# A change to a kernel

A Trainium2 kernel in raw Bass. Each change is traced through the code before it is run; then its result is given, and at the end why.

## The inputs

From the reference program:

~~~python
kernel_name = 'mk_adaln_d1_jaxref_r4_9c84b6'
~~~

The reference program's inputs, by name, type and shape:

~~~text
L0_attn_X: float32 [4, 512, 512]
L0_attn_W_in: float32 [1536, 512]
L0_attn_b_in: float32 [1536]
L0_attn_W_out: float32 [512, 512]
L0_attn_b_out: float32 [512]
L0_ffn_gate_w: float32 [64, 512]
L0_ffn_gu_w: float32 [64, 256, 512]
L0_ffn_dp_w: float32 [64, 512, 128]
L0_ffn_sh_gate_w: float32 [128, 512]
L0_ffn_sh_up_w: float32 [128, 512]
L0_ffn_sh_down_w: float32 [512, 128]
L0_ffn_sh_gate1_w: float32 [1, 512]
L0_c: float32 [4, 512]
L0_wmod: float32 [512, 3072]
~~~

## The kernel

This version passes the check below. Parts that the changes do not touch are left out, as marked.

~~~python
from contextlib import ExitStack
import numpy as np
import concourse.bass as bass
from concourse import mybir
ALU = mybir.AluOpType
ACT = mybir.ActivationFunctionType
F32 = mybir.dt.float32
BF16 = mybir.dt.bfloat16
I32 = mybir.dt.int32
U32 = mybir.dt.uint32
P = 128
BATCH = 4
SEQ = 512
D = 512
KC = D // P
TPB = SEQ // P
TOKENS = BATCH * SEQ
TILES = TOKENS // P
ROT = D // 2
HALF = ROT // 2
EXPERTS = 64
TOPK = 8
INNER = 128
EV = EXPERTS + 1
GU = 2 * INNER
WROW = KC * GU + D
WSLOTS = 4
SLOT_COLS = TOKENS // P
PAIRS = TOKENS * TOPK
XW = D + EXPERTS
EXPERT_TILES = TOKENS * TOPK // P + EXPERTS
PLAN = EXPERT_TILES + 8
# ... lines 33 to 38 stand in the diff
BACK = 5
SOON = 2
FIRST_SUMS = 2 * BACK
EARLY = 2
LATE = TOPK - EARLY
BY_PE = 4
NMOD = 6
LN_EPS = 1e-5
NEG = -3.0e38
ROOT_GUESS = 1.8348545e-20
C_ID, C_TRI, C_TRI65, C_FLAT = 0, 128, 256, 256 + EV
CONSTS = C_FLAT + PLAN
PICKS = [(7, 6, 5), (4, 3), (2, 1), (0,)]
PARTS = [(1, 4), (4, 6), (6, 8), (8, 27), (27, 46), (46, EXPERTS + 1)]
PART_OF_TILE = [0, 0, 0, 1, 1, 2, 2, 5]
class Tally:
    def __init__(self, sem, start=0):
        self.sem, self.start, self.n = sem, start, 0
    def mark(self, ins):
        ins.then_inc(self.sem, 1)
        self.n += 1
        return self.start + self.n
def build(nc, x_in, w_in, b_col, b_row, w_out, b_out, gates, experts, c_t, w_mod, tables, rope_rows,
          rope_cols, out):
    slots = nc.dram_tensor("slot_table", [P * EXPERTS * SLOT_COLS, 1], I32)
    h2_rows = nc.dram_tensor("h2_rows", [TOKENS, XW], F32)
    y_rows = nc.dram_tensor("y_rows", [PAIRS, D], F32)
    h2t_kept = nc.dram_tensor("h2t_kept", [P, KC * SEQ], F32)
    mod_rows = nc.dram_tensor("mod_rows", [BATCH, NMOD * D], F32)
    ctx = ExitStack()
    with ctx:
        def sb(name, shape, dt=F32):
            return ctx.enter_context(nc.sbuf_tensor(name, shape, dt))
        def sem(name):
            return ctx.enter_context(nc.semaphore(name))
        x = sb("x", [P, TILES * D])
        front = sb("front", [P, KC * NMOD * D])
        region = [front[:, i * KC * D:(i + 1) * KC * D] for i in range(NMOD)]
        wmod = [region[i].rearrange("p (k d) -> p k d", k=KC) for i in (0, 3, 4, 1, 2, 5)]
        hT = region[0].rearrange("p (k s) -> p k s", k=KC)
        qT = region[1].rearrange("p (k s) -> p k s", k=KC)
        woa = region[2].rearrange("p (k s) -> p k s", k=KC)
        kv = region[3].rearrange("p (i d) -> p i d", i=TPB)
        kb, vb, rope_t, res_t = (region[4][:, i * D:(i + 1) * D] for i in range(4))
        rope_q = [region[5][:, D:2 * D], region[5][:, 2 * D:3 * D]]
        shared_w = sb("shared_w", [P, WROW])
# ... lines 85 to 87 left out
        wqkv = sb("wqkv", [P, KC * 3 * D])
        win = wqkv[:, :].rearrange("p (k e) -> p k e", k=KC)
        down_w = [region[5][:, 3 * D:4 * D]]
# ... lines 91 to 105 left out
        ident = const[:, C_ID:C_ID + P]
# ... lines 107 to 110 left out
        pair = sb("pair", [P, TILES, TOPK], I32)
        first_row = sb("first_row", [P, EXPERTS], I32)
# ... lines 113 to 118 left out
        mean_var = sb("mean_var", [P, TILES, 2])
        rstd = sb("rstd", [P, TILES])
        shift = sb("shift", [P, TILES])
        std = sb("std", [P, TILES])
# ... lines 123 to 130 left out
        asum = sb("asum", [P, KC])
        logit = sb("logit", [P, TPB, EV])
        topv = sb("topv", [P, TPB, TOPK])
        ntop = sb("ntop", [P, TPB])
        replaced = sb("replaced", [P, TPB, EXPERTS])
        mask = sb("mask", [P, TPB, EV], BF16)
        seen = sb("seen", [P, TPB + 1, EV], BF16)
        etop = sb("etop", [P, TPB, EXPERTS])
        wtok = sb("wtok", [P, TPB, EXPERTS])
        esum = sb("esum", [P, TPB])
        esh = sb("esh", [P, TPB])
        rsum = sb("rsum", [P, TPB])
        sh1 = sb("sh1", [P, TPB])
        gate_sh = sb("gate_sh", [P, TILES])
        rank_i = sb("rank_i", [P, TPB, EXPERTS], I32)
        rank_c = sb("rank_c", [P, TPB, EXPERTS], I32)
        key = sb("key", [P, TPB, EXPERTS])
        ktop = sb("ktop", [P, TILES, TOPK])
        spot = sb("spot", [P, TPB, TOPK], I32)
        spot_p = sb("spot_p", [P, TPB, TOPK], I32)
        spot_c = sb("spot_c", [P, TPB, TOPK], I32)
        place = [sb(f"place{i}", [P, TPB, TOPK], I32) for i in range(2)]
        arow = region[5][0:1, 0:D]
        count_f = sb("count_f", [EV, 1])
        count_i = sb("count_i", [EV, 1], I32)
        tiles_i = sb("tiles_i", [EV, 1], I32)
        tiles_f = sb("tiles_f", [EV, 1])
        col_step = sb("col_step", [EV, 1])
        cum = sb("cum", [EV, 1])
        past = sb("past", [EV, PLAN])
        plan_f = sb("plan_f", [1, 2, PLAN])
        plan = sb("plan", [1, 2, PLAN], I32)
        cum_i = sb("cum_i", [1, EV], I32)
        rounds_f = sb("rounds_f", [1, 1])
        rounds_i = sb("rounds_i", [1, 1], I32)
        xg = [front[:, i * XW:(i + 1) * XW] for i in range(ROUND)]
        gid = sb("gid", [P, ROUND], I32)
# ... lines 168 to 174 stand in the diff
        back_half = [[(wqkv if h[0] >= 20 else front)[:, (h[0] % 20) * D:(h[0] % 20 + LATE // 2) * D]
                      .rearrange("p (k d) -> p k d", k=LATE // 2) for h in halves] for halves in back_at]
        back = [[half[:, k, :] for half in halves for k in range(LATE // 2)] for halves in back_half]
        early = ([wo[:, i, :] for i in range(4)] + [xn[:, i, :] for i in range(4)] + [h2[:, i, :] for i in range(4)]
                 + [rows_a[:, i, :] for i in range(3)] + [rows_b[:, i, :] for i in range(2)] + [bias_kv[:, i, :] for i in range(2)]
                 + [r[:, 2 * i:2 * i + 2, :].rearrange("p a c -> p (a c)") for r in (kcos, ksin) for i in range(2)]
                 + [qcos[:, :], qsin[:, :], shared_act[:, :], shared_inter[:, :]]
                 + [shared_w[:, i * D:(i + 1) * D] for i in range(3)] + [region[5][:, i * D:(i + 1) * D] for i in (2, 3)])
        early = [early[k * TILES:(k + 1) * TILES] for k in range(EARLY)]
        assert all(len(e) == TILES for e in early)
        modr = [h2[0:BATCH, 0:3, :], h2T[0:BATCH, 0:3, :]]
        bout_r = h2[0:BATCH, 3, :]
        first = [h2T[0:BATCH, 3, :], shared_inter[0:BATCH, :]]
        mod_t = [shared_w[0:BATCH, i * D:(i + 1) * D] for i in range(3)]
# ... lines 189 to 194 stand in the diff
        s_wmod_part = [sem(f"s_wmod0_{k}") for k in range(KC)]
        s_wmod = [sem(f"s_wmod{i}") for i in range(NMOD)]
        s_x0 = sem("s_x0")
        s_x1 = sem("s_x1")
        s_xrest = sem("s_xrest")
        s_win = [sem("s_win_q"), sem("s_win_k"), sem("s_win_v")]
        s_att = sem("s_att")
        s_late = sem("s_late")
        s_modw = sem("s_modw")
        s_rows_a = sem("s_rows_a")
        s_rows_b = sem("s_rows_b")
        s_rows_g = sem("s_rows_g")
        s_prefill = sem("s_prefill")
        s_h2w = sem("s_h2w")
        s_kept = sem("s_kept")
        s_again = sem("s_again")
        s_scat = [sem("s_scat0"), sem("s_scat1")]
        s_scat_last = [sem(f"s_scat_last{i}") for i in range(len(PICKS))]
        s_tbl = [sem(f"s_tbl{i}") for i in range(len(PARTS))]
        s_fill = sem("s_fill")
        s_silu = sem("s_silu")
        s_mod = sem("s_mod")
        s_modv = sem("s_modv")
        s_modT = sem("s_modT")
        s_modr = sem("s_modr")
        s_first = sem("s_first")
        s_cst = sem("s_cst")
        s_v = sem("s_v")
        s_vl = sem("s_vl")
        s_va = sem("s_va")
        s_vb = sem("s_vb")
        s_vq = sem("s_vq")
        s_vc = sem("s_vc")
        s_vd = sem("s_vd")
        s_mv = sem("s_mv")
        s_xn = sem("s_xn")
        s_pres = sem("s_pres")
# ... lines 232 to 257 left out
        s_sht = sem("s_sht")
# ... lines 259 to 286 left out
        s_xT = sem("s_xT")
        s_G = sem("s_G")
        s_sl = sem("s_sl")
        s_in = sem("s_in")
        s_I = sem("s_I")
        s_iT = sem("s_iT")
        s_d = sem("s_d")
# ... lines 294 to 307 left out
        x_tiles = x[:, :].rearrange("p (g d) -> p g d", g=TILES)
# ... lines 309 to 311 left out
        def x_at(g):
            return x[:, bass.ds(g * D, D)]
# ... lines 314 to 317 left out
        FIRST_TURN = (3, 5, 6, 7)
# ... lines 319 to 325 left out
        HT = TPB // 2
# ... lines 327 to 333 left out
        def rounds_used(eng):
            return eng.value_load(rounds_i[0:1, 0:1], min_val=0, max_val=ROUNDS - 1) + 1
        block = ctx.enter_context(nc.Block())
        @block.sync
        def _(sp):
# ... lines 339 to 383 left out
            sp.dma_start(slots[:, :].rearrange("(p c) w -> p (c w)", p=P), tbl[:, 0:EXPERTS * SLOT_COLS]).then_inc(s_prefill, 16)
# ... lines 385 to 405 left out
            def load_w(e):
                slot = (e & (WSLOTS - 1)) * WROW
                sp.dma_start(wqkv[:, bass.ds(slot, WROW)], experts[bass.ds(e, 1)].rearrange("o p w -> (o p) w")).then_inc(s_w, 16)
# ... lines 409 to 433 left out
            def next_w(e):
                done = sp.value_load(cum_i[0:1, bass.ds(e - WSLOTS, 1)], min_val=1, max_val=EXPERT_TILES)
                sp.wait_ge(s_d, done)
# ... lines 437 to 440 left out
            def all_landed(e):
                tiles = sp.value_load(cum_i[0:1, e:e + 1], min_val=e, max_val=EXPERT_TILES)
# ... lines 443 to 445 left out
            def read_early(k, groups):
                all_landed(EXPERTS - (TOPK - 1 - k))
# ... lines 448 to 451 left out
            with sp.Fori(WSLOTS + 1, EXPERTS - 3) as e:
                next_w(e)
            for e in range(EXPERTS - 3, EV):
                next_w(e)
                n = e - (EXPERTS - 3)
                read_early(n // 2, range(TILES // 2 * (n % 2), TILES // 2 * (n % 2 + 1)))
            all_landed(EXPERTS - LATE // 2)
            for g in range(3):
                read_back(g, 1)
            for g in range(3, BACK):
                done = sp.value_load(cum_i[0:1, EXPERTS - BACK + g:EXPERTS - BACK + g + 1], min_val=1, max_val=EXPERT_TILES)
                sp.wait_ge(s_d, done)
# ... lines 464 to 469 left out
            sp.wait_ge(s_w, 16 * EXPERTS)
            for g in range(BACK, BACK + SOON):
                refill_second(g)
            used = rounds_used(sp)
            for landed in s_sc:
                sp.wait_ge(landed, used * (16 * ROUND // YBUFS))
# ... lines 476 to 480 left out
            for g in range(TILES):
                if g + BACK < TILES:
# ... lines 483 to 488 left out
            sp.wait_ge(s_out, 16 * TILES)
        @block.gpsimd
        def _(pool):
            pool.iota(tbl[:, :], pattern=[[0, DUMMY_COL + 1]], base=PAIRS, channel_multiplier=0).then_inc(s_fill, 1)
            pool.iota(pair[:, :, :], pattern=[[P * TOPK, TILES], [1, TOPK]], base=0, channel_multiplier=TOPK).then_inc(s_fill, 1)
            pool.iota(first_row[:, :], pattern=[[TOKENS, EXPERTS]], base=0, channel_multiplier=0).then_inc(s_fill, 1)
            def put_pair(b, i, k, done):
                pool.indirect_dma_start(
                    out=slots[:, :], out_offset=bass.IndirectOffsetOnAxis(ap=place[b % 2][:, i, k:k + 1], axis=0),
# ... lines 498 to 519 left out
            def gather(t, s):
                if not (isinstance(t, int) and t < ROUND):
# ... lines 522 to 524 left out
                pool.indirect_dma_start(
                    out=xg[s], out_offset=None, in_=h2_rows[:, :],
                    in_offset=bass.IndirectOffsetOnAxis(ap=gid[:, s:s + 1], axis=0),
                    bounds_check=TOKENS - 1, oob_is_err=False).then_inc(s_xg[s], 16)
            def put_rows(t, s):
# ... lines 530 to 532 left out
                pool.indirect_dma_start(
                    out=y_rows[:, :], out_offset=bass.IndirectOffsetOnAxis(ap=sid[:, s:s + 1], axis=0),
# ... lines 535 to 559 left out
            used = rounds_used(pool)
            with pool.Fori(1, ROUNDS) as r:
                with pool.If(r < used):
                    round_pool(r)
            for n in range(AHEAD):
                pool.wait_ge(s_xg[n], used * 16 + 16)
            for k in range(EARLY):
                pool.wait_ge(s_early[k], 16 * TILES)
            for g in range(FIRST_SUMS, TILES):
                pool.tensor_tensor(early[0][g], early[0][g], early[1][g], ALU.add).then_inc(s_pool_sum, 1)
        @block.scalar
        def _(sc):
            sc.wait_ge(s_cT, 16)
            sc.activation(silu_c[:, :], cT[:, :], ACT.Silu).then_inc(s_silu, 1)
# ... lines 574 to 653 left out
            def shared_silu(b):
# ... lines 655 to 658 left out
                sc.activation(act_of[b], bank[gate_banks[b]][:, :], ACT.Silu).then_inc(s_shs, 1)
            norm1(0)
            turned_h(0)
            key_norms(0)
            take_q(0, range(0, 3))
            norm1(1)
            take_q(0, range(3, KC))
            turned_h(1)
            for b in range(BATCH):
                if b + 1 < BATCH:
                    norm2(b)
                    key_norms(b + 1, range(0, 1))
                    turned_h2(b, range(0, 2))
                    key_norms(b + 1, range(1, 2))
                    turned_h2(b, range(2, KC))
                    exponents(b)
                    key_norms(b + 1, range(2, TPB))
                    take_q(b + 1, range(0, 3))
                    if b + 2 < BATCH:
                        norm1(b + 2)
                    take_q(b + 1, range(3, KC))
                else:
                    norm2_half(b, 0)
                    turned_h2_half(b, 0)
                    norm2_half(b, 1)
                    turned_h2_half(b, 1)
                    exponents(b)
                if b + 2 < BATCH:
                    turned_h(b + 2, range(0, 2))
                if b == 0:
                    shared_silu(0)
                if b + 2 < BATCH:
                    turned_h(b + 2, range(2, KC))
            for b in range(1, BATCH):
                shared_silu(b)
            def take_x(t, s):
                sc.wait_ge(s_T, t + 1)
                if not (isinstance(t, int) and t < 4):
                    sc.wait_ge(s_G, t - 3)
# ... lines 698 to 706 stand in the diff
                    sc.wait_ge(s_in, t - ROUND + 1)
                    sc.wait_ge(s_sc[s % YBUFS], 16 * (ROUND // YBUFS) * r + 16 * (s // YBUFS - 1))
                e = ((col >> (SLOT_COLS.bit_length() - 1)) + (EXPERTS - 1)) & (EXPERTS - 1)
                sc.activation(wgt[:, s:s + 1], xg[s][:, bass.ds(e + D, 1)], ACT.Copy).then_inc(s_wgt, 1)
# ... lines 711 to 717 stand in the diff
                        sc.wait_ge(s_tbl[PART_OF_TILE[s]], 16)
                    else:
                        for i in range(3, len(PARTS)):
# ... lines 721 to 728 stand in the diff
            with sc.Fori(1, ROUNDS) as r:
                with sc.If(r < used):
                    round_act(r)
        @block.vector
        def _(ve):
            def step(t, ins):
                ve.wait_ge(t.sem, t.mark(ins))
            t0 = Tally(s_v)
            ve.memset(ones_bf[:, :], 1.0).then_inc(s_cst, 1)
            ve.memset(ones1[:, :], 1.0).then_inc(s_cst, 1)
            ve.memset(mask[:, :, 0:1], 1.0).then_inc(s_cst, 1)
            ve.memset(seen[:, TPB, :], 0.0).then_inc(s_cst, 1)
            def one_over_root(t, n, to, last, cols=slice(0, TPB)):
                step(t, ve.tensor_scalar(to.bitcast(I32), var[:, n, cols].bitcast(I32), 1, 0x7fffffff,
                                         ALU.logical_shift_right, ALU.bitwise_xor))
                step(t, ve.tensor_scalar(to, to, ROOT_GUESS, None, ALU.mult))
                for i in range(3):
                    step(t, ve.scalar_tensor_tensor(out=corr[:, n, cols], in0=to, scalar=-0.5, in1=to, op0=ALU.mult, op1=ALU.mult))
                    step(t, ve.tensor_tensor(corr[:, n, cols], corr[:, n, cols], var[:, n, cols], ALU.mult))
                    done = ve.scalar_tensor_tensor(out=to, in0=corr[:, n, cols], scalar=1.5, in1=to, op0=ALU.add, op1=ALU.mult)
                    if last is None or i < 2:
                        step(t, done)
                    else:
                        done.then_inc(last, 1)
            def stats1(b):
                t = Tally(s_vl, (2 * TPB + 13) * b)
                at = slice(b * TPB, (b + 1) * TPB)
                if b:
                    ve.wait_ge(s_mv, b)
                for i in range(TPB):
                    a = t.mark(ve.bn_stats(stats[:, i, :], x_at(b * TPB + i)))
                for i in range(TPB):
                    ve.wait_ge(s_vl, a - TPB + 1 + i)
                    apart(ve)
                    c = t.mark(ve.bn_aggr(mean_var[:, b * TPB + i, :], stats[:, i, :]))
                ve.wait_ge(s_vl, c)
                step(t, ve.tensor_scalar(var[:, 0, :], mean_var[:, at, 1], LN_EPS, None, ALU.add))
# ... lines 766 to 875 left out
            def places(b):
# ... lines 877 to 882 left out
                step(t, ve.tensor_tensor(rank_c[:, :, :], rank_i[:, :, :],
                                         first_row[:, :].unsqueeze(1).to_broadcast([P, TPB, EXPERTS]), ALU.bitwise_or))
# ... lines 885 to 894 left out
            def weights(b):
# ... lines 896 to 905 left out
                ve.tensor_tensor(wtok[:, :, :], wtok[:, :, :], rsum[:, :].unsqueeze(2).to_broadcast([P, TPB, EXPERTS]),
# ... lines 907 to 956 left out
            def places_half(b, j, t):
# ... lines 958 to 965 left out
                step(t, ve.tensor_tensor(rank_c[:, at, :], rank_i[:, at, :],
                                         first_row[:, :].unsqueeze(1).to_broadcast([P, HT, EXPERTS]), ALU.bitwise_or))
# ... lines 968 to 1002 left out
            def scale_down(b):
                ve.wait_ge(s_rows_g, 16 * BATCH)
                ve.wait_ge(s_shw, 16)
                ve.tensor_tensor(down_w[b], shared_w[:, KC * GU:WROW], rows_g[:, b, :], ALU.mult).then_inc(s_dw, 1)
            def shared_sum(b, tiles=range(TPB)):
                for i in tiles:
                    g = b * TPB + i
                    ve.wait_ge(s_shd, g + 1)
                    ve.scalar_tensor_tensor(out=x_at(g), in0=bank[down_banks[b][i]][:, :], scalar=gate_sh[:, g:g + 1],
                                            in1=x_at(g), op0=ALU.mult, op1=ALU.add).then_inc(s_sht, 1)
            def tokens(t, n):
                col = ve.value_load(plan[0:1, 0, bass.ds(t, 1)], min_val=0, max_val=DUMMY_COL)
                if not (isinstance(t, int) and t < ROUND):
                    ve.wait_ge(s_T, t - ROUND + 1)
                ve.tensor_scalar(gid[:, n:n + 1], tbl[:, bass.ds(col, 1)], TOPK.bit_length() - 1, None,
# ... lines 1018 to 1039 left out
            for b in range(BATCH):
# ... lines 1041 to 1066 left out
                else:
# ... lines 1068 to 1078 left out
                        choose_half(b, j, tc)
                        places_half(b, j, td)
                    finish_h2(ve, b)
                    weights(b)
                    ve.wait_ge(s_cnt, 1)
                    step(t0, ve.tensor_copy(count_i[:, :], bank[6][0:EV, 0:1]))
                    step(t0, ve.tensor_scalar(count_f[:, :], count_i[:, :], float(P - 1), None, ALU.add))
                    step(t0, ve.tensor_copy(count_i[:, :], count_f[:, :]))
                    step(t0, ve.tensor_scalar(tiles_i[:, :], count_i[:, :], 7, None, ALU.logical_shift_right))
                    step(t0, ve.tensor_copy(tiles_f[:, :], tiles_i[:, :]))
                    step(t0, ve.tensor_scalar(tiles_f[:, :], tiles_f[:, :], 1.0, None, ALU.max))
                    step(t0, ve.memset(tiles_f[0:1, :], 0.0))
                    step(t0, ve.tensor_scalar(col_step[:, :], tiles_f[:, :], -1.0, float(SLOT_COLS), ALU.mult, ALU.add))
                    ve.tensor_copy(tiles_f[:, :], tiles_f[:, :]).then_inc(s_ntile, 1)
                    ve.wait_ge(s_cum, 1)
                    step(t0, ve.tensor_copy(cum[:, :], bank[6][0:EV, 1:2]))
                    t0.mark(ve.tensor_copy(cum_i[:, :], bank[6][0:1, 8:8 + EV]))
                    step(t0, ve.tensor_scalar(rounds_f[:, :], bank[6][0:1, 8 + EV - 1:8 + EV], -1.0, None, ALU.add))
                    step(t0, ve.tensor_copy(rounds_i[:, :], rounds_f[:, :]))
                    step(t0, ve.tensor_scalar(rounds_i[:, :], rounds_i[:, :], ROUND.bit_length() - 1, None, ALU.logical_shift_right))
                    ve.tensor_scalar(past[:, :], const[0:EV, C_FLAT:C_FLAT + PLAN], cum[:, 0:1], None, ALU.is_ge).then_inc(s_past, 1)
                    shared_inner(KEPT)
                    ve.wait_ge(s_flat, 1)
                    t0.mark(ve.tensor_tensor(plan_f[:, 0, :], bank[7][0:1, 0:PLAN], const[0:1, C_FLAT:C_FLAT + PLAN], ALU.add))
                    step(t0, ve.tensor_scalar(plan_f[:, 1, :], bank[7][0:1, 256:256 + PLAN], float(EV - 1), None, ALU.min))
                    step(t0, ve.tensor_scalar(plan_f[:, 0, :], plan_f[:, 0, :], float(DUMMY_COL), None, ALU.min))
                    ve.tensor_copy(plan[:, 0, :], plan_f[:, 0, :]).then_inc(s_plan, 1)
                    ve.tensor_copy(plan[:, 1, :], plan_f[:, 1, :]).then_inc(s_plan, 1)
                    ve.wait_ge(s_plan, 2)
                    first_tokens(range(0, 3))
                    shared_inner(HELD)
                    shared_sum(KEPT)
                    first_tokens(range(3, 5))
                    shared_inner(LAST)
                    shared_sum(HELD)
                    shared_sum(LAST)
                    ve.wait_ge(s_sht, TILES)
# ... lines 1116 to 1125 stand in the diff
                if not (isinstance(t, int) and t < YBUFS):
                    ve.wait_ge(s_sc[s % YBUFS], 16 * (ROUND // YBUFS) * r + 16 * (s // YBUFS))
# ... lines 1128 to 1136 stand in the diff
                    if n < AHEAD:
                        first_tokens([n])
                    else:
                        if n == AHEAD:
                            for i in range(3, len(PARTS)):
                                ve.wait_ge(s_tbl[i], 16)
                        tokens(n, n % ROUND)
            def round_ve(r):
                for s in range(ROUND):
                    t = r * ROUND + s
                    if isinstance(r, int):
# ... lines 1148 to 1166 stand in the diff
                ve.wait_ge(s_fl[g % BACK][1], 16 * (g // BACK + 1))
                step(tf, ve.tensor_tensor(part[4], part[4], part[5], ALU.add))
                ve.tensor_tensor(into[g], into[g], part[4], ALU.add).then_inc(s_pre, 1)
            def early_pair(g):
                ve.tensor_tensor(early[0][g], early[0][g], early[1][g], ALU.add).then_inc(s_esum, 1)
            for k in range(EARLY):
                ve.wait_ge(s_early[k], 16 * TILES)
            for g in range(BACK):
                late_pair(g, early[1])
            ve.wait_ge(s_pre, BACK)
            for g in range(FIRST_SUMS):
                early_pair(g)
            for g in range(TILES):
                if g < FIRST_SUMS:
                    ve.wait_ge(s_esum, g + 1)
                else:
                    ve.wait_ge(s_pool_sum, g - FIRST_SUMS + 1)
                if g >= BACK:
                    late_pair(g, early[0])
                    ve.wait_ge(s_pre, g + 1)
                ve.wait_ge(s_ft, g + 1)
                step(tf, ve.tensor_tensor(early[0][g], early[0][g], sum_bank[g % BACK][:, :], ALU.add))
                step(tf, ve.tensor_tensor(early[0][g], early[0][g], rows_g[:, g // TPB, :], ALU.mult))
                ve.tensor_tensor(x_at(g), x_at(g), early[0][g], ALU.add).then_inc(s_fo, 1)
        @block.tensor
        def _(pe):
            pe.wait_ge(s_silu, 1)
            def modulate(m):
                if m:
                    pe.wait_ge(s_wmod[m], 16)
                for k in range(KC):
                    if m == 0:
                        pe.wait_ge(s_wmod_part[k], 16)
                    mm = pe.matmul(mod_bank[m], silu_c[:, k * BATCH:(k + 1) * BATCH], wmod[m][:, k, :],
                                   start=(k == 0), stop=(k == KC - 1))
                mm.then_inc(s_mod, 1)
            modulate(0)
            modulate(1)
            pe.wait_ge(s_const, 16)
            for c in range(KC):
                for i in range(TPB):
                    if c == 0:
                        pe.wait_ge(s_xn, i + 1)
                    mm = pe.transpose(bank[FIRST_TURN[c]][:, i * P:(i + 1) * P], xn[:, i, c * P:(c + 1) * P], ident)
                mm.then_inc(s_tpA, 1)
            pe.wait_ge(s_first, 1)
            for m in range(2):
                for c in range(KC):
                    at = (m * KC + c) * BATCH
                    mm = pe.transpose(bank[2][:, at:at + BATCH], first[m][:, c * P:(c + 1) * P], ident[0:BATCH, 0:BATCH])
            mm.then_inc(s_modT, 1)
            modulate(2)
            def turn_h(b, part=range(KC)):
                for c in part:
# ... lines 1221 to 1226 left out
                    for i in range(TPB):
                        if c == 0:
                            pe.wait_ge(s_xn, TPB * b + i + 1)
                        mm = pe.transpose(bank[c % 2][:, i * P:(i + 1) * P], xn[:, i, c * P:(c + 1) * P], ident)
                    mm.then_inc(s_tpA, 1)
            def keys_values(b, *groups):
                pe.wait_ge(s_hT, KC * (b + 1))
                if b >= 2:
                    pe.wait_ge(s_sht, TPB)
                for i, j in groups or [(i, j) for i in range(TPB) for j in range(2)]:
                    if i or b:
                        pe.wait_ge(s_kvr, 2 * TPB * b + 2 * (i - 1) + j + 1)
                    for k in range(KC):
                        mm = pe.matmul(bank[2 + j][:, :], hT[:, k, i * P:(i + 1) * P],
                                       win[:, k, (j + 1) * D:(j + 2) * D], start=(k == 0), stop=(k == KC - 1))
                    mm.then_inc(s_kv, 1)
            def queries(b, part=range(KC)):
                for c in part:
# ... lines 1245 to 1248 left out
                    for k in range(KC):
                        mm = pe.matmul(bank[4 + c % 2][:, :], win[:, k, c * P:(c + 1) * P], hT[:, k, :],
                                       start=(k == 0), stop=(k == KC - 1))
                    mm.then_inc(s_q, 1)
            def sum_keys(b):
# ... lines 1254 to 1257 left out
                for i in range(TPB):
                    mm = pe.matmul(bank[7][0:1, :], krn[:, i:i + 1], kv[:, i, :], start=(i == 0), stop=(i == TPB - 1))
                mm.then_inc(s_ar, 1)
            def turn_sums(b):
# ... lines 1262 to 1267 left out
                for c in range(KC):
                    mm = pe.matmul(bank[6][:, c:c + 1], arow[:, c * P:(c + 1) * P], ones1[0:1, :], start=True, stop=True)
                mm.then_inc(s_as, 1)
            def project(b, i):
# ... lines 1272 to 1277 left out
                for k in range(KC):
                    mm = pe.matmul(bank[4 + i % 2][:, :], qT[:, k, i * P:(i + 1) * P], woa[:, k, :],
                                   start=(k == 0), stop=(k == KC - 1))
                mm.then_inc(s_o, 1)
            def turn_h2(b, part=range(KC)):
# ... lines 1283 to 1286 left out
                for c in part:
                    if c >= 2:
                        pe.wait_ge(s_h2T, KC * b + c - 1)
                    for i in range(TPB):
                        mm = pe.transpose(bank[c % 2][:, i * P:(i + 1) * P], h2[:, i, c * P:(c + 1) * P], ident)
                    mm.then_inc(s_tpC, 1)
            def score(b):
# ... lines 1294 to 1297 left out
                for i in range(TPB):
                    for k in range(KC):
                        mm = pe.matmul(bank[7][:, i * EV:(i + 1) * EV], h2T[:, k, i * P:(i + 1) * P], gate_w[:, k, :],
                                       start=(k == 0), stop=(k == KC - 1))
                    mm.then_inc(s_g, 1)
            def turn_h2_half(b, j):
# ... lines 1304 to 1306 left out
                for c in range(KC):
                    for i in range(HT):
                        o = HT * P * (c % 2) + i * P
                        mm = pe.transpose(bank[c // 2][:, o:o + P], h2[:, HT * j + i, c * P:(c + 1) * P], ident)
                    if c % 2:
                        mm.then_inc(s_tpC, 1)
            def score_half(b, j):
# ... lines 1314 to 1316 left out
                for i in range(HT * j, HT * j + HT):
                    for k in range(KC):
                        mm = pe.matmul(bank[7][:, i * EV:(i + 1) * EV], xn[:, k, i * P:(i + 1) * P], gate_w[:, k, :],
                                       start=(k == 0), stop=(k == KC - 1))
                    mm.then_inc(s_g, 1)
            def shared_gate_up(b, halves=range(2)):
# ... lines 1323 to 1330 left out
                if b == KEPT:
                    pe.wait_ge(s_sht, TPB)
                for j in halves:
                    for k in range(KC):
                        at = k * GU + j * INNER
                        mm = pe.matmul(bank[gate_banks[b] + j][:, :], shared_w[:, at:at + INNER], h2T_of[b][:, k, :],
                                       start=(k == 0), stop=(k == KC - 1))
                if j == 1:
                    mm.then_inc(s_shg, 1)
            def shared_down(b, tiles=range(TPB)):
                pe.wait_ge(s_shi, b + 1)
                pe.wait_ge(s_dw, b + 1)
                for i in tiles:
                    if b == 0 and i >= 2:
                        pe.wait_ge(s_sht, i - 1)
                    if b == KEPT and i == 2:
                        pe.wait_ge(s_plan, 2)
                    if b == HELD and i >= 2:
                        pe.wait_ge(s_sht, TPB * KEPT + i - 1)
                    if b == LAST and i >= 2:
                        pe.wait_ge(s_sht, TPB * HELD + i - 1)
                    if b == LAST and i < 2:
                        pe.wait_ge(s_sht, TPB * KEPT + i + 3)
# ... lines 1354 to 1376 left out
            for m in range(2):
                for c in range(KC):
                    at = (m * KC + c) * BATCH
                    mm = pe.transpose(bank[0][:, at:at + BATCH], modr[1][:, m, c * P:(c + 1) * P], ident[0:BATCH, 0:BATCH])
            mm.then_inc(s_modT, 1)
# ... lines 1382 to 1403 left out
                    keys_values(b + 1, (1, 1))
                    turn_h2(b, range(2, KC))
                    keys_values(b + 1, (2, 0))
                    score(b)
                    keys_values(b + 1, (2, 1), (3, 0))
                    rank(b)
                    keys_values(b + 1, (3, 1))
                    queries(b + 1, range(0, 2))
                    sum_keys(b + 1)
                    queries(b + 1, range(2, 3))
                    turn_sums(b + 1)
                    queries(b + 1, range(3, KC))
                    if b == 0:
                        shared_gate_up(0)
                    if b + 2 < BATCH:
                        turn_h(b + 2, range(0, 2))
            shared_gate_up(KEPT)
            pe.wait_ge(s_rd, BATCH)
            pe.matmul(bank[6][0:EV, 0:1], seen[:, TPB, :], ones_bf[:, 0:1], start=True, stop=True).then_inc(s_cnt, 1)
            shared_gate_up(HELD, range(0, 1))
            pe.wait_ge(s_ntile, 1)
            pe.matmul(bank[6][0:EV, 1:2], const[0:EV, C_TRI65:C_TRI65 + EV], tiles_f[:, :], start=True, stop=True)
            pe.matmul(bank[6][0:1, 8:8 + EV], tiles_f[:, :], const[0:EV, C_TRI65:C_TRI65 + EV],
                      start=True, stop=True).then_inc(s_cum, 1)
            shared_gate_up(HELD, range(1, 2))
            pe.wait_ge(s_past, 1)
            pe.matmul(bank[7][0:1, 0:PLAN], col_step[:, :], past[:, :], start=True, stop=True)
            pe.matmul(bank[7][0:1, 256:256 + PLAN], ones1[0:EV, :], past[:, :], start=True, stop=True).then_inc(s_flat, 1)
            shared_down(KEPT)
            shared_gate_up(LAST)
            shared_down(HELD)
            shared_down(LAST)
            def turn(t, r, s):
                pe.wait_ge(s_xg[s], 16 * (r + 1))
                if not (isinstance(t, int) and t < 2):
                    pe.wait_ge(s_xT, t - 1)
                for k in range(KC):
                    mm = pe.transpose(bank[s % 2][:, k * P:(k + 1) * P], xg[s][:, k * P:(k + 1) * P], ident)
# ... lines 1442 to 1462 stand in the diff
            def round_pe(r):
# ... lines 1464 to 1509 stand in the diff
            for g in range(TILES):
                if g >= BACK:
                    pe.wait_ge(s_fo, g - BACK + 1)
                    late_row(g, BY_PE - 1).then_inc(s_row3, 1)
                for k in range(BY_PE - 2):
                    late_row(g, k)
                late_row(g, BY_PE - 2).then_inc(s_ft, 1)
def _constants():
    c = np.zeros((P, CONSTS), np.float32)
    c[:, C_ID:C_ID + P] = np.eye(P)
    c[:, C_TRI:C_TRI + P] = np.triu(np.ones((P, P)), 1)
    c[:EV, C_TRI65:C_TRI65 + EV] = np.triu(np.ones((EV, EV)))
    c[:, C_FLAT:C_FLAT + PLAN] = np.arange(PLAN)
    inv = (1.0 / np.float32(10000.0) ** (np.arange(0, ROT, 2, dtype=np.float32) / np.float32(ROT))).astype(np.float32)
    freqs = np.arange(SEQ, dtype=np.float32)[:, None] * inv[None, :]
    cos = np.cos(freqs.astype(np.float64)).astype(np.float32)
    sin = np.sin(freqs.astype(np.float64)).astype(np.float32)
    by_row = lambda a: np.ascontiguousarray(a.reshape(TPB, P, ROT).transpose(1, 0, 2))
    rows = np.stack([by_row(np.concatenate([cos, cos], 1)), by_row(np.concatenate([-sin, sin], 1))])
    cols = np.ascontiguousarray(np.stack([cos.T, sin.T]))
    return c, rows, cols
def _layout(i):
    g = {n: np.asarray(a) for n, a in i.items()}
    order = np.concatenate([np.arange(0, ROT, 2), np.arange(1, ROT, 2), np.arange(ROT, D)])
    qkv = np.concatenate([order, D + order, 2 * D + order])
    chunks = lambda a: np.ascontiguousarray(a.reshape(KC, P, -1).transpose(1, 0, 2))
    w_in = chunks(g["L0_attn_W_in"][qkv].T)
    b_in = g["L0_attn_b_in"][qkv]
    w_out = chunks(g["L0_attn_W_out"].T[order])
    gates = chunks(np.concatenate([g["L0_ffn_sh_gate1_w"], g["L0_ffn_gate_w"]]).T)
    gu = np.concatenate([np.concatenate([g["L0_ffn_sh_gate_w"], g["L0_ffn_sh_up_w"]])[None], g["L0_ffn_gu_w"]])
    gu = gu.transpose(0, 2, 1).reshape(EV, KC, P, GU).transpose(0, 2, 1, 3).reshape(EV, P, KC * GU)
    dp = np.concatenate([g["L0_ffn_sh_down_w"][None], g["L0_ffn_dp_w"]]).transpose(0, 2, 1)
    experts = np.ascontiguousarray(np.concatenate([gu, dp], 2))
    c_t = np.ascontiguousarray(g["L0_c"].reshape(BATCH, KC, P).transpose(2, 1, 0).reshape(P, -1))
    w_mod = chunks(g["L0_wmod"])
    c, rows, cols = _constants()
# ... lines 1547 to 1564 left out
~~~

## The check

Each version is built for the chip and then run in the instruction-level simulator with its race detector on. The run must end, and the outputs must be finite and agree with the reference within bounds. A version can fail by a data race, a semaphore race, a deadlock, NaN or inf, wrong values, a read of memory that it has not written, or a refusal by the build. The simulator fills memory that was never written with NaN and refuses most reads of bytes that still belong to an earlier tile.

## Change 1, to the kernel above

~~~diff
--- before.py
+++ after.py
@@ -33,6 +33,10 @@
 ROUND = 8
 AHEAD = 7
 YBUFS = 4
+RING = 4
+TURN_AHEAD = 3
+INTER_BACK = 2
+DOWN_BACK = 4
 ROUNDS = EXPERT_TILES // ROUND
 assert AHEAD <= ROUND == PLAN - EXPERT_TILES
 DUMMY_COL = EV * SLOT_COLS
@@ -168,7 +172,8 @@
         sid = sb("sid", [P, ROUND], I32)
         wgt = sb("wgt", [P, ROUND])
         xT = [h2T[:, i, :].rearrange("p (k t) -> p k t", k=KC) for i in range(4)]
-        act, inter, iT = ([region[5][:, (2 * j + i) * P:(2 * j + i + 1) * P] for i in range(2)] for j in range(3))
+        act = [region[3][:, 3 * D + i * P:3 * D + (i + 1) * P] for i in range(RING)]
+        inter, iT = ([region[5][:, (RING * j + i) * P:(RING * j + i + 1) * P] for i in range(RING)] for j in range(2))
         yb = [region[4][:, i * D:(i + 1) * D] for i in range(YBUFS)]
         back_at = [((0, 1, 2), (9, 10, 11)), ((3, 4, 5), (12, 13, 14)), ((6, 7, 8), (23, 24, 25)),
                    ((16, 17, 18), (26, 27, 28)), ((20, 21, 22), (29, 30, 31))]
@@ -189,6 +194,8 @@
         bank = [ctx.enter_context(nc.psum_tensor(f"bank{i}", [P, 512], F32)) for i in range(8)]
         sum_bank = [bank[i] for i in (0, 1, 2, 3, 6)]
         mod_bank = [bank[m][0:BATCH, :] for m in (0, 1, 4, 6, 7, 0)]
+        gu_bank = [bank[2 + i % 2][:, i // 2 * GU:(i // 2 + 1) * GU] for i in range(RING)]
+        inter_bank = [bank[6 + i % 2][:, i // 2 * P:(i // 2 + 1) * P] for i in range(RING)]
         s_const = sem("s_const")
         s_cT = sem("s_cT")
         s_small = sem("s_small")
@@ -698,9 +705,9 @@
                 sc.activation(h2T[:, s % 4, :], bank[s % 2][:, :], ACT.Copy).then_inc(s_xT, 1)
             def silu(t, s):
                 sc.wait_ge(s_G, t + 1)
-                if not (isinstance(t, int) and t < 2):
-                    sc.wait_ge(s_in, t - 1)
-                sc.activation(act[s % 2], bank[2 + s % 2][:, 0:INNER], ACT.Silu).then_inc(s_sl, 1)
+                if not (isinstance(t, int) and t < RING):
+                    sc.wait_ge(s_in, t - RING + 1)
+                sc.activation(act[s % RING], gu_bank[s % RING][:, 0:INNER], ACT.Silu).then_inc(s_sl, 1)
             def own_pairs(t, r, s):
                 col = sc.value_load(plan[0:1, 0, bass.ds(t, 1)], min_val=0, max_val=DUMMY_COL)
                 if not (isinstance(t, int) and t < ROUND):
@@ -711,7 +718,7 @@
                 sc.activation(sid[:, s:s + 1], tbl[:, bass.ds(col, 1)], ACT.Copy).then_inc(s_sid, 1)
             def round_act(r):
                 for s in range(ROUND):
-                    take_x(r * ROUND + s + 2, s + 2)
+                    take_x(r * ROUND + s + TURN_AHEAD, s + TURN_AHEAD)
                     if not isinstance(r, int):
                         pass
                     elif s + 1 < ROUND:
@@ -721,8 +728,8 @@
                             sc.wait_ge(s_tbl[i], 16)
                     own_pairs(r * ROUND + s, r, s)
                     silu(r * ROUND + s, s)
-            take_x(0, 0)
-            take_x(1, 1)
+            for n in range(TURN_AHEAD):
+                take_x(n, n)
             sc.wait_ge(s_plan, 2)
             round_act(0)
             used = rounds_used(sc)
@@ -1116,10 +1123,10 @@
             def gated(t, s):
                 ve.wait_ge(s_wgt, t + 1)
                 ve.wait_ge(s_sl, t + 1)
-                if not (isinstance(t, int) and t < 2):
-                    ve.wait_ge(s_I, t - 1)
-                ve.scalar_tensor_tensor(out=inter[s % 2], in0=bank[2 + s % 2][:, INNER:GU],
-                                        scalar=wgt[:, s:s + 1], in1=act[s % 2],
+                if not (isinstance(t, int) and t < RING):
+                    ve.wait_ge(s_I, t - RING + 1)
+                ve.scalar_tensor_tensor(out=inter[s % RING], in0=gu_bank[s % RING][:, INNER:GU],
+                                        scalar=wgt[:, s:s + 1], in1=act[s % RING],
                                         op0=ALU.mult, op1=ALU.mult).then_inc(s_in, 1)
             def take_y(t, r, s):
                 ve.wait_ge(s_d, t + 1)
@@ -1128,9 +1135,9 @@
                 ve.tensor_copy(yb[s % YBUFS], bank[4 + s % 2][:, :]).then_inc(s_y, 1)
             def take_inter(t, s):
                 ve.wait_ge(s_I, t + 1)
-                if not (isinstance(t, int) and t < 2):
-                    ve.wait_ge(s_d, t - 1)
-                ve.tensor_copy(iT[s % 2], bank[6 + s % 2][:, 0:P]).then_inc(s_iT, 1)
+                if not (isinstance(t, int) and t < RING):
+                    ve.wait_ge(s_d, t - RING + 1)
+                ve.tensor_copy(iT[s % RING], inter_bank[s % RING]).then_inc(s_iT, 1)
             LISTS = [(), (5,), (6,), (7, 8), (9, 10), (11, 12), (13,), (14,)]
             def first_lists(s):
                 for n in LISTS[s]:
@@ -1148,19 +1155,20 @@
                         first_lists(s)
                     else:
                         tokens(t + AHEAD, (s + AHEAD) % ROUND)
-                    if not (isinstance(t, int) and t < 1):
-                        take_inter(t - 1, (s - 1) % 2)
+                    if not (isinstance(t, int) and t < INTER_BACK):
+                        take_inter(t - INTER_BACK, (s - INTER_BACK) % ROUND)
                     gated(t, s)
-                    if not (isinstance(t, int) and t < 2):
-                        take_y(t - 2, r if s >= 2 else r - 1, (s - 2) % ROUND)
+                    if not (isinstance(t, int) and t < DOWN_BACK):
+                        take_y(t - DOWN_BACK, r if s >= DOWN_BACK else r - 1, (s - DOWN_BACK) % ROUND)
             round_ve(0)
             used = rounds_used(ve)
             with ve.Fori(1, ROUNDS) as r:
                 with ve.If(r < used):
                     round_ve(r)
-            take_inter(used * ROUND - 1, ROUND - 1)
-            take_y(used * ROUND - 2, used - 1, ROUND - 2)
-            take_y(used * ROUND - 1, used - 1, ROUND - 1)
+            for n in range(DOWN_BACK):
+                if n < INTER_BACK:
+                    take_inter(used * ROUND - INTER_BACK + n, ROUND - INTER_BACK + n)
+                take_y(used * ROUND - DOWN_BACK + n, used - 1, ROUND - DOWN_BACK + n)
             tf = Tally(s_fm)
             def late_pair(g, into):
                 part = back[g % BACK]
@@ -1442,21 +1450,22 @@
                 mm.then_inc(s_T, 1)
             def gate_up(t, s, w):
                 for k in range(KC):
-                    mm = pe.matmul(bank[2 + s % 2][:, 0:GU], xT[s % 4][:, k, :], wqkv[:, bass.ds(w + k * GU, GU)],
+                    mm = pe.matmul(gu_bank[s % RING], xT[s % 4][:, k, :], wqkv[:, bass.ds(w + k * GU, GU)],
                                    start=(k == 0), stop=(k == KC - 1))
                 mm.then_inc(s_G, 1)
             def down(t, s, w):
                 pe.wait_ge(s_iT, t + 1)
                 if not (isinstance(t, int) and t < 2):
                     pe.wait_ge(s_y, t - 1)
-                pe.matmul(bank[4 + s % 2][:, :], iT[s % 2], wqkv[:, bass.ds(w + KC * GU, D)],
+                pe.matmul(bank[4 + s % 2][:, :], iT[s % RING], wqkv[:, bass.ds(w + KC * GU, D)],
                           start=True, stop=True).then_inc(s_d, 1)
             def turn_inter(t, s):
                 pe.wait_ge(s_in, t + 1)
-                if not (isinstance(t, int) and t < 2):
-                    pe.wait_ge(s_iT, t - 1)
-                pe.transpose(bank[6 + s % 2][:, 0:P], inter[s % 2], ident).then_inc(s_I, 1)
-            kept = [pe.alloc_register(n) for n in ("pe_last_but_one_at", "pe_last_at", "pe_next_at", "pe_next_loads")]
+                if not (isinstance(t, int) and t < RING):
+                    pe.wait_ge(s_iT, t - RING + 1)
+                pe.transpose(inter_bank[s % RING], inter[s % RING], ident).then_inc(s_I, 1)
+            kept = [pe.alloc_register(f"pe_at_{DOWN_BACK - n}_back") for n in range(DOWN_BACK + 1)]
+            kept_loads = pe.alloc_register("pe_next_loads")
             def expert_of(t):
                 e = pe.value_load(plan[0:1, 1, bass.ds(t, 1)], min_val=1, max_val=EXPERTS)
                 return (e & (WSLOTS - 1)) * WROW, e * 16
@@ -1464,46 +1473,47 @@
                 again = not isinstance(r, int)
                 w, loaded = {}, {}
                 if again:
-                    for i in range(3):
-                        w[i - 2] = pe.snap(kept[i], min_val=0, max_val=(WSLOTS - 1) * WROW)
-                    loaded[0] = pe.snap(kept[3], min_val=16, max_val=16 * EXPERTS)
+                    for i in range(DOWN_BACK + 1):
+                        w[i - DOWN_BACK] = pe.snap(kept[i], min_val=0, max_val=(WSLOTS - 1) * WROW)
+                    loaded[0] = pe.snap(kept_loads, min_val=16, max_val=16 * EXPERTS)
                 else:
                     w[0], loaded[0] = expert_of(r * ROUND)
                 for s in range(ROUND):
                     t = r * ROUND + s
-                    turn(t + 2, r + (s + 2) // ROUND, (s + 2) % ROUND)
+                    turn(t + TURN_AHEAD, r + (s + TURN_AHEAD) // ROUND, (s + TURN_AHEAD) % ROUND)
                     pe.wait_ge(s_w, loaded[s])
                     pe.wait_ge(s_xT, t + 1)
                     if not again and s == 0:
                         pe.wait_ge(s_sht, TPB * (HELD + 1))
                     gate_up(t, s, w[s])
                     w[s + 1], loaded[s + 1] = expert_of(t + 1)
-                    if not again and s == 1:
+                    if not again and s == INTER_BACK:
                         pe.wait_ge(s_sht, TILES)
-                    if again or t >= 1:
-                        turn_inter(t - 1, (s - 1) % 2)
-                    if again or t >= 2:
-                        down(t - 2, (s - 2) % 2, w[s - 2])
-                for i in range(3):
-                    pe.reg_mov(kept[i], w[ROUND - 2 + i])
-                pe.reg_mov(kept[3], loaded[ROUND])
+                    if again or t >= INTER_BACK:
+                        turn_inter(t - INTER_BACK, (s - INTER_BACK) % ROUND)
+                    if again or t >= DOWN_BACK:
+                        down(t - DOWN_BACK, (s - DOWN_BACK) % ROUND, w[s - DOWN_BACK])
+                for i in range(DOWN_BACK + 1):
+                    pe.reg_mov(kept[i], w[ROUND - DOWN_BACK + i])
+                pe.reg_mov(kept_loads, loaded[ROUND])
             pe.wait_ge(s_plan, 2)
             pe.wait_ge(s_shi, BATCH)
-            turn(0, 0, 0)
-            turn(1, 0, 1)
+            for n in range(TURN_AHEAD):
+                turn(n, 0, n)
             round_pe(0)
             used = rounds_used(pe)
             with pe.Fori(1, ROUNDS) as r:
                 with pe.If(r < used):
                     round_pe(r)
             end = used * ROUND
-            turn_inter(end - 1, 1)
-            for n in range(2):
-                down(end - 2 + n, n, pe.snap(kept[n], min_val=0, max_val=(WSLOTS - 1) * WROW))
+            for n in range(DOWN_BACK):
+                if n < INTER_BACK:
+                    turn_inter(end - INTER_BACK + n, ROUND - INTER_BACK + n)
+                down(end - DOWN_BACK + n, ROUND - DOWN_BACK + n, pe.snap(kept[n], min_val=0, max_val=(WSLOTS - 1) * WROW))
             def late_row(g, k):
                 pe.wait_ge(s_fl[g % BACK][k // (LATE // 2)], 16 * (g // BACK + 1))
                 return pe.matmul(sum_bank[g % BACK][:, :], ident, back[g % BACK][k], start=(k == BY_PE - 1), stop=(k == BY_PE - 2))
-            pe.wait_ge(s_xT, end + 2)
+            pe.wait_ge(s_xT, end + TURN_AHEAD)
             apart(pe)
             for g in range(BACK):
                 late_row(g, BY_PE - 1).then_inc(s_row3, 1)
~~~

### Trace

1. The hunks, in order.
- Constants: `RING = 4`, `TURN_AHEAD = 3`, `INTER_BACK = 2`, `DOWN_BACK = 4`.
- SBUF: `act` becomes four slots in `region[3]` at `3*D`; `inter` and `iT` become four slots each in `region[5]`.
- PSUM: `gu_bank[i]` is `bank[2 + i%2]`, columns `i//2*256` onward; `inter_bank[i]` is `bank[6 + i%2]`, columns `i//2*128` onward.
- ScalarE `silu`: wait on `s_in` becomes `t-3`; reads `gu_bank`.
- `round_act` and its prologue: `take_x` runs three tiles ahead.
- VectorE `gated`: wait on `s_I` becomes `t-3`; `take_inter`: wait on `s_d` becomes `t-3`.
- `round_ve` and its tail: `take_inter(t-2)`, `take_y(t-4)`.
- TensorE `gate_up`, `down`, `turn_inter`: ring indices; wait on `s_iT` becomes `t-3`; five `kept` registers plus `kept_loads`.
- `round_pe`, prologue, tail: `turn(t+3)`, `turn_inter(t-2)`, `down(t-4)`, final wait `s_xT >= end+3`.

2. SBUF placement. `XW` = 576, so the eight `xg` slots cover `front` columns 0 to 4608. A region is 2048 columns. `act` lies at 6144+1536 = 7680 to 8192, clear of `xg` and of `yb` (8192 to 10240). `inter` lies at 10240 to 10752 and `iT` at 10752 to 11264; the old layout reached 11008. `early` slots from `region[5]` start at `2*D`, column 11264, exactly where `iT` ends. `down_w[0]` starts at 11776. No new overlap inside the expert loop, and no new allocation.

3. Does `read_back` land on `act`? Group 1 second half is `(12, 13, 14)`: columns 6144 to 7680, ending where `act` starts. Group 3 first half starts at 16·512 = 8192. Row 15 is in no group. Group 4 first half has `h[0]` = 20 and lives in `wqkv`. The earlier user of 7680 to 8192 is `kv[:, 3, :]`, read by `sum_keys` and other matmuls; `silu(0)` waits `s_G >= 1`, raised by a later matmul, and the Trainium skill, page TensorE, states that matmuls complete in program order. The question closes on that wait.

4. Deadlock from the longer look-ahead? PE step t: `turn(t+3)` waits `s_xT >= t+2`, meaning `take_x(t+1)`, issued in ScalarE step t-2. `take_x(t+3)` in ScalarE step t waits `s_T >= t+4` (PE step t) and `s_G >= t` (`gate_up(t-1)`). Prologue: `turn(2)` waits `s_xT >= 1`, from `take_x(0)`, which needs only `turn(0)`. VectorE step t: `take_inter(t-2)` needs `s_I >= t-1` (PE step t) and `s_d >= t-5` (`down(t-6)`, step t-2). `down(t-4)` needs `s_iT >= t-3` (VectorE step t-2) and `s_y >= t-5` (`take_y(t-6)`, step t-2). The engine-to-engine chain has no cycle. `xT` slot `(t+3)%4` was last read by `gate_up(t-1)`, covered by `s_G >= t`.

5. Weight slots. `next_w(e)` waits until `s_d` reaches `cum_i[e-4]`. With one tile per expert, PE step t needs expert e while the downs issued are those through t-5; expert e-4 ends at tile t-4, whose `down` comes after the wait `s_w >= loaded[s]` in step t. That would be a cycle if `cum_i[e-4]` counts expert e-4 inclusively, which the upper-triangular `C_TRI65` constant gives, and if three experts in a row each had one tile followed by a new one. The mean load is 16384/64 = 256 tokens, about two or three tiles per expert, so experts e-3 to e-1 normally span six tiles or more. This depends on data and is unlikely; it would also come late in the run.

6. PSUM banks 2 and 3. Before, `gate_up(t)` had to follow `gated(t-2)`, the last reader of the same bank. That order came from `turn_inter(t-2)` in PE step t-1, which waited `s_in >= t-1`. Now PE step t-1 holds `turn_inter(t-3)`, waiting `s_in >= t-2`, which covers only `gated(t-3)`. `turn_inter(t-2)` is issued after `gate_up(t)`.

7. First trips by hand. `gate_up(0)` writes bank 2, columns 0 to 256. `gate_up(2)` writes `gu_bank[2]`, bank 2, columns 256 to 512. Waits on PE between the two: `turn(4)` needs `s_xg[4]` and `s_xT >= 3`; `turn(5)` needs `s_xg[5]` and `s_xT >= 4`; then `s_w` and `s_xT >= 3`. In steps 0 and 1 no `turn_inter` runs since t < 2. `s_xT >= 4` is raised by `take_x(3)`, which ScalarE issues in step 0 before `silu(0)`. So `gate_up(2)` is not ordered after `silu(0)`, which reads bank 2 columns 0 to 128, nor after `gated(0)`, which reads columns 128 to 256.

8. Could the gather chain order them? `s_xg[5]` follows `tokens(5)`, which `first_lists(1)` issues in VectorE step 1, after `gated(0)` in step 0. The gather's own waits are in lines left out. If it waits on the increment of `tokens(5)`, tile 2 might be covered through VectorE order. A middle trip may lack that cover: t = 10, s = 2. `turn(13)` waits on gather 13, from `tokens(13)` in VectorE step 6. `s_xT >= 12` comes from `take_x(11)` in ScalarE step 8, issued before `silu(8)`. The newest `s_in` wait is `>= 8` (`gated(7)`); `down(5)` waits on `take_inter(5)` (step 7) and `take_y(3)` (step 7). In the printed lines nothing reaches `gated(8)` or `silu(8)`, which read bank 2 columns 0 to 256 while `gate_up(10)` writes columns 256 to 512. The Trainium skill, page PSUM, states that two engines on one bank and quadrant collide even at disjoint columns, and that guarding must go by bank. All 128 partitions are involved. By the printed lines this is likely an unordered PSUM bank conflict.

9. Banks 6 and 7. `turn_inter(t)` waits `s_iT >= t-3`, covering `take_inter(t-4)`, the same columns. The other half of the bank is read by `take_inter(t-2)`. `turn_inter(t)` also waits `s_in >= t+1`, from `gated(t)`, which VectorE issues right after `take_inter(t-2)` in step t. That covers it through VectorE's order, with no wait naming `s_iT >= t-1`.

10. Accumulation bits. The four matmuls of `gate_up(t)` are consecutive, with `start` on k = 0; a later `start` clears bits, not data, so values in the other half survive.

11. Tails and registers. `kept[i] = w[4+i]` becomes `w[-4..0]` in the next round; the tail uses `kept[0..3]` for tiles end-4 to end-1, which match. Turns total end+3 and `take_x` totals end+3, matching the final wait. `turn(end+2)` uses slot 2, below `AHEAD` = 7, so its gather exists. Whether the extra live registers fit, the Trainium skill does not say.

12. Weighing. No printed line gives the build a reason to refuse. The weight-slot cycle of step 5 needs rare data. The conflict on banks 2 and 3 is structural: in the printed lines no semaphore chain links `gate_up(t)` to `silu(t-2)` or `gated(t-2)`. The forecast is a data race, reported as a PSUM bank conflict between `gate_up` and the readers of the other half of its bank.

Verdict before the run: it fails with a data race (chance of passing: 14 in 100).

### Result

The version failed with a data race.

~~~text
PsumBankConflict: PSUM bank conflict (core 0): PE WRITE(bank3) and the earlier Activation READ(bank3) both use PSUM bank 3, partitions 0-31, and nothing orders them: the earlier instruction is Activation instruction #144 and engine PE is only synchronized with Activation instructions through #141.
Prior Instruction I-1780 : ACT Activation wait:S[s_G]>=4 out=[dt.float32@front_set+8064:[[12288, 128], [1, 128]]] in=[dt.float32@bank3_set+256:[[512, 128], [1, 128]], 0, 1, 0] func=ActivationFunctionType.Silu  update:S[s_sl]++1
Current Instruction I-5864 :  PE Matmult out=[dt.float32@bank3_set:[[512, 128], [1, 256]]] in=[dt.float32@wqkv_set:R[PE_tmp_5862][[6144, 128], [1, 256]], dt.float32@h2T_set+512:[[2048, 128], [1, 128]]] start_tensor_calc=True stop_tensor_calc=False tile_size=(128, 128) tile_position=(0, 0) 
~~~

## Trying a fix

Steps 6 to 8 found it: the Activation READ, `s_G` >= 4 at `bank3` column 256, is `silu(3)`; the PE WRITE at column 0 is `gate_up(5)`. `gate_up` must wait for `gated(t - 2)`. The `turn_inter` wait of step 9 is made explicit, by bank.

~~~diff
--- before.py
+++ after.py
@@ -1450,4 +1450,6 @@
                 mm.then_inc(s_T, 1)
             def gate_up(t, s, w):
+                if not (isinstance(t, int) and t < 2):
+                    pe.wait_ge(s_in, t - 1)
                 for k in range(KC):
                     mm = pe.matmul(gu_bank[s % RING], xT[s % 4][:, k, :], wqkv[:, bass.ds(w + k * GU, GU)],
@@ -1462,6 +1464,6 @@
             def turn_inter(t, s):
                 pe.wait_ge(s_in, t + 1)
-                if not (isinstance(t, int) and t < RING):
-                    pe.wait_ge(s_iT, t - RING + 1)
+                if not (isinstance(t, int) and t < 2):
+                    pe.wait_ge(s_iT, t - 1)
                 pe.transpose(inter_bank[s % RING], inter[s % RING], ident).then_inc(s_I, 1)
             kept = [pe.alloc_register(f"pe_at_{DOWN_BACK - n}_back") for n in range(DOWN_BACK + 1)]
~~~

`gated(t-2)` waits on `s_sl`, so the new `s_in` count covers both readers of the bank. It needs only `gate_up(t-2)` and earlier work on TensorE, so the wait closes no cycle; `take_inter(t-2)` likewise precedes `gated(t)`. The SBUF rings keep their own waits. What remains is a hidden fault: the weight-slot deadlock of step 5, or the order of gathers and row writes in left-out Pool lines. A pass is likely. Chance of passing: 77 in 100.

The patched version passed the check.

The run, which was not on a chip, confirms the `s_in` wait in `gate_up`. The patch cures the fault; the SBUF rings stay. The `s_iT` hunk, not tested alone, repeats VectorE's order. "It needs only `gate_up(t-2)` and earlier work" is false: `take_inter(t-4)` needs `turn_inter(t-4)`, issued after `gate_up(t-2)`, still before `gate_up(t)`.

## Why change 1 failed

The rule is in the Trainium skill, page PSUM: two engines that access one bank and quadrant at the same time collide even at disjoint columns. On a chip an overlap raises `PSUM_COLLISION`, and the colliding read mostly returns wrong data.

In the original kernel the call `turn_inter(t - 1, ...)`, one step before `gate_up(t)`, served tile t-2 and waited for `gated(t-2)`. `INTER_BACK = 2` moved that wait behind the matmul.

The trace in hindsight. Step 6 and the bank rule in step 8 decided it. Step 7's "`gate_up(2)` is not ordered after `silu(0)`" and step 12's "no semaphore chain links" are likely false for t = 2, 3 and 4. There `turn(t+3)` waits on gathers 5, 6 and 7, whose token steps in `first_lists` follow `gated(0)`, `gated(1)` and `gated(2)`. `tokens(8)` precedes `gated(3)`, so t = 5 is first, as reported. That chain rests on the gather's left-out waits, as step 8 noted.

The build ran, which settles step 11's register doubt. The patched version names step 9's order with a wait on `s_iT`; the failed run lacked that wait and ended with the report on bank 3. Step 5's weight-slot cycle likely remains, since `DOWN_BACK` is unchanged; a pass on these inputs does not rule it out. Step 5's "it would also come late in the run" is false: `next_w` starts at expert 5, so the cycle can come as early as that expert's first tile.

To carry over. When a software pipeline is deepened and PSUM ring slots share a bank, check that each matmul is ordered against the accesses by other engines to every slot in that bank and quadrant, not only to its own columns. List also the waits that ordered it indirectly and have now moved behind it.
